# Raw-engine kernel for the full block: complex attention, relative-position 16-head attention and top-4 MoE gate over 8 batches, hand-placed semaphores

A Trainium2 kernel in raw Bass, reviewed for correctness before it was run.

## The reference

~~~python
import numpy as np
import jax
import jax.numpy as jnp
def _softmax(x, axis=-1):
    return jax.nn.softmax(x, axis=axis)
def _gelu(x):
    return jax.nn.gelu(x, approximate=True)
def _silu(x):
    return jax.nn.silu(x)
def _sigmoid(x):
    return jax.nn.sigmoid(x)
def _layernorm(x, axis=-1, eps=1e-05):
    m = jnp.mean(x, axis=axis, keepdims=True)
    v = jnp.var(x, axis=axis, keepdims=True)
    return (x - m) / jnp.sqrt(v + eps)
def _scatter_add(tgt, idx, src, axis=0):
    return tgt.at[idx].add(src)
def _segment_sum(src, seg, n):
    return jax.ops.segment_sum(src, seg, n)
kernel_name = 'mk_recurrent_d1_jaxref_r8_50cd53'
def setup_inputs(seed: int=0):
    np.random.seed(seed)
    _w = jnp.asarray
    def _L0_attn_setup():
        import math
        import jax, jax.numpy as jnp
        import numpy as np
        B, S, D = (4, 256, 128)
        def _complex_proj(x, W, b):
            p = jnp.einsum('bsd,ed->bse', x, W) + b
            p = p.reshape(*x.shape[:-1], x.shape[-1], 2)
            return (p[..., 0], p[..., 1])
        key = jax.random.key(seed)
        ks = jax.random.split(key, 9)
        sd = 1.0 / math.sqrt(D)
        return {'hidden_states': jax.random.normal(ks[0], (B, S, D), jnp.float32), 'Wq': jax.random.normal(ks[1], (2 * D, D), jnp.float32) * sd, 'bq': jax.random.normal(ks[2], (2 * D,), jnp.float32) * 0.01, 'Wk': jax.random.normal(ks[3], (2 * D, D), jnp.float32) * sd, 'bk': jax.random.normal(ks[4], (2 * D,), jnp.float32) * 0.01, 'Wv': jax.random.normal(ks[5], (2 * D, D), jnp.float32) * sd, 'bv': jax.random.normal(ks[6], (2 * D,), jnp.float32) * 0.01, 'Wo': jax.random.normal(ks[7], (D, 2 * D), jnp.float32) * sd, 'bo': jax.random.normal(ks[8], (D,), jnp.float32) * 0.01}
    _L0_attn_in = _L0_attn_setup()
    def _L0_ffn_setup():
        import jax, jax.numpy as jnp
        import numpy as np
        D = 128
        H = 16
        HD = D // H
        E = 32
        ES = 128
        K = 4
        B, S = (2, 128)
        ROPE_BASE = 10000.0
        def _layernorm(x, g, b):
            m = x.mean(-1, keepdims=True)
            v = ((x - m) ** 2).mean(-1, keepdims=True)
            return (x - m) * jax.lax.rsqrt(v + 1e-05) * g + b
        def _forward(src, wq, wk, wv, wp, wo, ln1_g, ln1_b, ln2_g, ln2_b, sel_w, keys, values):
            Bs, Ss, Ds = src.shape
            scale = 1.0 / jnp.sqrt(jnp.array(HD, dtype=src.dtype))
            x = _layernorm(src, ln1_g, ln1_b)
            q = (x @ wq).reshape(Bs, Ss, H, HD)
            k = (x @ wk).reshape(Bs, Ss, H, HD)
            v = (x @ wv).reshape(Bs, Ss, H, HD)
            pos = jnp.arange(Ss - 1, -Ss, -1, dtype=src.dtype)
            inv_freq = 1.0 / ROPE_BASE ** (jnp.arange(0, Ds, 2, dtype=src.dtype) / Ds)
            ang = pos[:, None] * inv_freq[None, :]
            pe = jnp.concatenate([jnp.sin(ang), jnp.cos(ang)], axis=-1)
            p = (pe @ wp).reshape(2 * Ss - 1, H, HD)
            ac = jnp.einsum('bihd,bjhd->bhij', q, k)
            bd_full = jnp.einsum('bihd,phd->bhip', q, p)
            rel = jnp.arange(Ss)[:, None] - jnp.arange(Ss)[None, :] + (Ss - 1)
            bd = bd_full[:, :, jnp.arange(Ss)[:, None], rel]
            att = jax.nn.softmax((ac + bd) * scale, axis=-1)
            attn_out = jnp.einsum('bhij,bjhd->bihd', att, v).reshape(Bs, Ss, Ds) @ wo
            src = src + attn_out
            x2 = _layernorm(src, ln2_g, ln2_b)
            sel = jax.nn.sigmoid(x2 @ sel_w)
            scores, idx = jax.lax.top_k(sel, K)
            gate = (jax.nn.one_hot(idx, E, dtype=sel.dtype) * scores[..., None]).sum(-2)
            h = jax.nn.relu(jnp.einsum('bsd,edh->bseh', x2, keys))
            moe_out = jnp.einsum('bseh,ehd,bse->bsd', h, values, gate)
            return src + moe_out
        key = jax.random.key(seed)
        ks = jax.random.split(key, 10)
        std_scale = np.sqrt(2.0 / 18)
        w_std = std_scale / np.sqrt(D)
        return {'src': jax.random.normal(ks[0], (B, S, D), jnp.float32), 'wq': jax.random.normal(ks[1], (D, H * HD), jnp.float32) * w_std, 'wk': jax.random.normal(ks[2], (D, H * HD), jnp.float32) * w_std, 'wv': jax.random.normal(ks[3], (D, H * HD), jnp.float32) * w_std, 'wp': jax.random.normal(ks[4], (D, H * HD), jnp.float32) * w_std, 'wo': jax.random.normal(ks[5], (H * HD, D), jnp.float32) * w_std, 'ln1_g': jnp.ones((D,), jnp.float32), 'ln1_b': jnp.zeros((D,), jnp.float32), 'ln2_g': jnp.ones((D,), jnp.float32), 'ln2_b': jnp.zeros((D,), jnp.float32), 'sel_w': jax.random.normal(ks[6], (D, E), jnp.float32) / np.sqrt(D), 'keys': jax.random.normal(ks[7], (E, D, ES), jnp.float32) * w_std, 'values': jax.random.normal(ks[8], (E, ES, D), jnp.float32) * (std_scale / np.sqrt(ES))}
    _L0_ffn_in = _L0_ffn_setup()
    _d = {'L0_attn_hidden_states': _L0_attn_in['hidden_states'], 'L0_attn_Wq': _L0_attn_in['Wq'], 'L0_attn_bq': _L0_attn_in['bq'], 'L0_attn_Wk': _L0_attn_in['Wk'], 'L0_attn_bk': _L0_attn_in['bk'], 'L0_attn_Wv': _L0_attn_in['Wv'], 'L0_attn_bv': _L0_attn_in['bv'], 'L0_attn_Wo': _L0_attn_in['Wo'], 'L0_attn_bo': _L0_attn_in['bo'], 'L0_ffn_wq': _L0_ffn_in['wq'], 'L0_ffn_wk': _L0_ffn_in['wk'], 'L0_ffn_wv': _L0_ffn_in['wv'], 'L0_ffn_wp': _L0_ffn_in['wp'], 'L0_ffn_wo': _L0_ffn_in['wo'], 'L0_ffn_ln1_g': _L0_ffn_in['ln1_g'], 'L0_ffn_ln1_b': _L0_ffn_in['ln1_b'], 'L0_ffn_ln2_g': _L0_ffn_in['ln2_g'], 'L0_ffn_ln2_b': _L0_ffn_in['ln2_b'], 'L0_ffn_sel_w': _L0_ffn_in['sel_w'], 'L0_ffn_keys': _L0_ffn_in['keys'], 'L0_ffn_values': _L0_ffn_in['values']}
    _x0 = _d['L0_attn_hidden_states']
    _d['L0_attn_hidden_states'] = jax.random.normal(jax.random.fold_in(jax.random.key(seed), 1), (8, 512, 128), dtype=_x0.dtype)
    del _x0
    return _d
def reference(L0_attn_hidden_states, L0_attn_Wq, L0_attn_bq, L0_attn_Wk, L0_attn_bk, L0_attn_Wv, L0_attn_bv, L0_attn_Wo, L0_attn_bo, L0_ffn_wq, L0_ffn_wk, L0_ffn_wv, L0_ffn_wp, L0_ffn_wo, L0_ffn_ln1_g, L0_ffn_ln1_b, L0_ffn_ln2_g, L0_ffn_ln2_b, L0_ffn_sel_w, L0_ffn_keys, L0_ffn_values):
    def _L0_attn_ref(hidden_states, Wq, bq, Wk, bk, Wv, bv, Wo, bo):
        import math
        import jax, jax.numpy as jnp
        import numpy as np
        B, S, D = (4, 256, 128)
        def _complex_proj(x, W, b):
            p = jnp.einsum('bsd,ed->bse', x, W) + b
            p = p.reshape(*x.shape[:-1], x.shape[-1], 2)
            return (p[..., 0], p[..., 1])
        dim = hidden_states.shape[-1]
        qr, qi = _complex_proj(hidden_states, Wq, bq)
        kr, ki = _complex_proj(hidden_states, Wk, bk)
        vr, vi = _complex_proj(hidden_states, Wv, bv)
        scale = 1.0 / math.sqrt(dim)
        scores = (jnp.einsum('bsd,btd->bst', qr, kr) + jnp.einsum('bsd,btd->bst', qi, ki)) * scale
        w = jax.nn.softmax(scores, axis=-1)
        o_r = jnp.einsum('bst,btd->bsd', w, vr)
        o_i = jnp.einsum('bst,btd->bsd', w, vi)
        out = jnp.stack([o_r, o_i], axis=-1).reshape(*hidden_states.shape[:-1], 2 * dim)
        return jnp.einsum('bse,de->bsd', out, Wo) + bo
    def _L0_ffn_ref(src, wq, wk, wv, wp, wo, ln1_g, ln1_b, ln2_g, ln2_b, sel_w, keys, values):
        import jax, jax.numpy as jnp
        import numpy as np
        D = 128
        H = 16
        HD = D // H
        E = 32
        ES = 128
        K = 4
        B, S = (2, 128)
        ROPE_BASE = 10000.0
        def _layernorm(x, g, b):
            m = x.mean(-1, keepdims=True)
            v = ((x - m) ** 2).mean(-1, keepdims=True)
            return (x - m) * jax.lax.rsqrt(v + 1e-05) * g + b
        def _forward(src, wq, wk, wv, wp, wo, ln1_g, ln1_b, ln2_g, ln2_b, sel_w, keys, values):
            Bs, Ss, Ds = src.shape
            scale = 1.0 / jnp.sqrt(jnp.array(HD, dtype=src.dtype))
            x = _layernorm(src, ln1_g, ln1_b)
            q = (x @ wq).reshape(Bs, Ss, H, HD)
            k = (x @ wk).reshape(Bs, Ss, H, HD)
            v = (x @ wv).reshape(Bs, Ss, H, HD)
            pos = jnp.arange(Ss - 1, -Ss, -1, dtype=src.dtype)
            inv_freq = 1.0 / ROPE_BASE ** (jnp.arange(0, Ds, 2, dtype=src.dtype) / Ds)
            ang = pos[:, None] * inv_freq[None, :]
            pe = jnp.concatenate([jnp.sin(ang), jnp.cos(ang)], axis=-1)
            p = (pe @ wp).reshape(2 * Ss - 1, H, HD)
            ac = jnp.einsum('bihd,bjhd->bhij', q, k)
            bd_full = jnp.einsum('bihd,phd->bhip', q, p)
            rel = jnp.arange(Ss)[:, None] - jnp.arange(Ss)[None, :] + (Ss - 1)
            bd = bd_full[:, :, jnp.arange(Ss)[:, None], rel]
            att = jax.nn.softmax((ac + bd) * scale, axis=-1)
            attn_out = jnp.einsum('bhij,bjhd->bihd', att, v).reshape(Bs, Ss, Ds) @ wo
            src = src + attn_out
            x2 = _layernorm(src, ln2_g, ln2_b)
            sel = jax.nn.sigmoid(x2 @ sel_w)
            scores, idx = jax.lax.top_k(sel, K)
            gate = (jax.nn.one_hot(idx, E, dtype=sel.dtype) * scores[..., None]).sum(-2)
            h = jax.nn.relu(jnp.einsum('bsd,edh->bseh', x2, keys))
            moe_out = jnp.einsum('bseh,ehd,bse->bsd', h, values, gate)
            return src + moe_out
        return _forward(src, wq, wk, wv, wp, wo, ln1_g, ln1_b, ln2_g, ln2_b, sel_w, keys, values)
    x = L0_attn_hidden_states
    xn = _layernorm(x, axis=-1)
    s = _L0_attn_ref(xn, L0_attn_Wq, L0_attn_bq, L0_attn_Wk, L0_attn_bk, L0_attn_Wv, L0_attn_bv, L0_attn_Wo, L0_attn_bo)
    g = _silu(_L0_ffn_ref(xn, L0_ffn_wq, L0_ffn_wk, L0_ffn_wv, L0_ffn_wp, L0_ffn_wo, L0_ffn_ln1_g, L0_ffn_ln1_b, L0_ffn_ln2_g, L0_ffn_ln2_b, L0_ffn_sel_w, L0_ffn_keys, L0_ffn_values))
    x = x + s * g
    return x
_drawn_inputs = setup_inputs
def setup_inputs(seed=0):
    import zlib
    import numpy as np
    out = dict(_drawn_inputs(seed))
    spreads = {'L0_ffn_ln1_g': (1.0, 0.6),
     'L0_ffn_ln1_b': (0.0, 0.8),
     'L0_ffn_ln2_g': (1.0, 0.6),
     'L0_ffn_ln2_b': (0.0, 0.8)}
    factors = {'L0_attn_bq': 8.0,
     'L0_attn_bk': 8.0,
     'L0_attn_bv': 6.788,
     'L0_attn_bo': 8.0,
     'L0_ffn_wq': 8.0,
     'L0_ffn_wk': 8.0,
     'L0_ffn_wv': 8.0,
     'L0_ffn_wp': 8.0,
     'L0_ffn_wo': 8.0,
     'L0_ffn_sel_w': 3.184,
     'L0_ffn_keys': 3.617,
     'L0_ffn_values': 3.003}
    for name, (base, spread) in spreads.items():
        noise = np.random.default_rng([zlib.crc32(name.encode()), seed]).standard_normal(out[name].shape)
        drawn = base * np.exp(spread * noise) if base else spread * noise
        out[name] = jnp.asarray(drawn.astype(out[name].dtype))
    for name, factor in factors.items():
        out[name] = (out[name] * factor).astype(out[name].dtype)
    return out
~~~

## The kernel

A first version; none has passed the check yet.

The kernel computes `x + s * silu(ffn)` for all eight batches in a per-engine loop, with every dependency written as a semaphore wait of the form `b * per[name] + k`. The relative-position term becomes 118 rotated sin/cos features, with the 20 lowest frequencies replaced by 15 interpolation nodes, so each head's score is one 127-row contraction that also carries the key product and the row maximum. Those contractions use float32r hi/lo pairs to keep fp32 accuracy. A tick schedule interleaves main attention, guard maxima, head scores, exponentials and PV products over eight PSUM banks.

~~~python
from contextlib import ExitStack
import concourse.bass as bass
from concourse import mybir
F32 = mybir.dt.float32
FR = mybir.dt.float32r
U32 = mybir.dt.uint32
ALU = mybir.AluOpType
ACT = mybir.ActivationFunctionType
X = mybir.AxisListType.X
P = 128
B, S = 8, 512
T = S // P
H, HD = 16, 8
E, TOPK = 32, 4
NF = 59
RF = 2 * NF
RQ = RF + HD
RK = RQ + 1
QH = 4
NQ = H // QH
USLOTS = 3
PSLOTS = 8
EPS = 1e-5
HEAD_SCALE = float(HD) ** -0.5
MAIN_SCALE = float(P) ** -0.5
GUARD_AT = 6
SCORE_AT = 27
NT = H * T
TICKS = SCORE_AT + NT + 10
MAIN_GUARD, MAIN_ROW, MAIN_SCORE, MAIN_OUT = 0, 4, 11, 20
def position_constants():
    import numpy as np
    freq = 1.0 / 10000.0 ** (np.arange(0, P, 2) / P)
    keep = 44
    n = NF - keep
    nodes2 = freq[keep] ** 2 * (1 + np.cos((2 * np.arange(n) + 1) * np.pi / (2 * n))) / 2
    nodes = np.sqrt(nodes2)
    low = freq[keep:]
    lag = np.array([[np.prod([(f * f - nodes2[m]) / (nodes2[k] - nodes2[m]) for m in range(n) if m != k])
                     for f in low] for k in range(n)])
    span = np.zeros((P, 2 * NF))
    for k in range(keep):
        span[k, k] = span[P // 2 + k, NF + k] = 1.0
    span[keep:P // 2, keep:NF] = (lag * low[None, :] / nodes[:, None]).T
    span[P // 2 + keep:, NF + keep:] = lag.T
    f = np.concatenate([freq[:keep], nodes])
    at = f[:, None] * np.arange(S)[None, :]
    sin, cos = np.sin(at), np.cos(at)
    swapped = np.concatenate([span[:, NF:], span[:, :NF]], axis=1)
    f32 = np.float32
    return {
        "c_span": np.concatenate([span, swapped], axis=1).astype(f32),
        "c_cos": np.concatenate([cos, cos]).astype(f32),
        "c_sin": np.concatenate([sin, -sin]).astype(f32),
        "c_key": np.concatenate([sin, cos]).astype(f32),
        "c_ident": np.eye(P, dtype=f32),
        "c_pick": np.concatenate([np.eye(E), np.eye(E)]).astype(f32),
        "c_iota": np.tile(np.arange(E, dtype=f32), (P, TOPK)),
    }
def build(nc, x, Wq, bq, Wk, bk, Wv, bv, Wo, bo, wq, wk, wv, wp, wo, ln1_g, ln1_b, ln2_g, ln2_b,
          sel_w, keys, values, c_span, c_cos, c_sin, c_key, c_ident, c_pick, c_iota, out):
    spill = nc.dram_tensor("spill", (4, P, S), F32, kind="Internal").ap()
    spill_w = nc.dram_tensor("spill_w", (2, P, 2 * RF), F32, kind="Internal").ap()
    spill_row = nc.dram_tensor("spill_row", (NQ, QH * T, P), F32, kind="Internal").ap()
    spill_main = nc.dram_tensor("spill_main", (T, P), F32, kind="Internal").ap()
    with ExitStack() as ctx:
        def sb(name, shape, dt=F32):
            return ctx.enter_context(nc.sbuf_tensor(name, shape, dt))
        def ps(name, shape, dt=F32):
            return ctx.enter_context(nc.psum_tensor(name, shape, dt))
        def sem(name):
            return ctx.enter_context(nc.semaphore(name))
        ident = sb("ident", [P, P])
        prob = sb("prob", [P, PSLOTS, S])
        key_table = prob[0:RF, 0, :]
        halves = [prob[:, 1 + n // 2, (n % 2) * 2 * P:(n % 2 + 1) * 2 * P] for n in range(6)]
        WqA, WkA, WvA, WoT = (v.rearrange("p (c n) -> p c n", c=2) for v in halves[0:4])
        WoA, span = halves[4], halves[5][:, 0:2 * RF]
        wpF, bo_row = prob[:, 4, 0:P], prob[:, 4, P:2 * P]
        biasA = sb("biasA", [P, 3, 2])
        wqk = sb("wqk", [P, P])
        wvo = sb("wvo", [P, P + 1])
        y_bias = sb("y_bias", [P, 1])
        bqbk = sb("bqbk", [P, 1])
        out_bias = sb("out_bias", [P, P])
        wqF, wkF, wvF, woF = (sb(n, [P, P]) for n in ("wqF", "wkF", "wvF", "woF"))
        selF = sb("selF", [P, E])
        lnF = sb("lnF", [P, 4])
        keysF = sb("keysF", [P, E, P])
        valsF = sb("valsF", [P, E, P])
        cosT = sb("cosT", [RF, S])
        sinT = sb("sinT", [RF, S])
        pick32 = sb("pick32", [2 * E, E])
        pick = sb("pick", [2 * E, E], FR)
        iota = sb("iota", [P, TOPK, E])
        w_hi = sb("w_hi", [P, 2 * RF], FR)
        w_lo = sb("w_lo", [P, 2 * RF], FR)
        turn_w = sb("turn_w", [P, NQ, 2 * RF], FR)
        xin = sb("xin", [P, T, P])
        xres = sb("xres", [P, T, P])
        xn = sb("xn", [P, T, P])
        zn = sb("zn", [P, T, P])
        stats = sb("stats", [P, T, 6])
        mv = sb("mv", [P, T, 2])
        rstd = sb("rstd", [P, T])
        var_eps = sb("var_eps", [P, T])
        minus_half = sb("minus_half", [P, T])
        xnT = sb("xnT", [P, S])
        xfT = sb("xfT", [P, S])
        yT = sb("yT", [P, S])
        vmain = sb("vmain", [P, T, P + 1])
        cmain = sb("cmain", [P, T])
        turn_q = sb("turn_q", [P, NQ, S], FR)
        vhead = sb("vhead", [P, T, H * (HD + 1) + 32])
        u_hi = sb("u_hi", [P, USLOTS, QH, S], FR)
        u_lo = sb("u_lo", [P, USLOTS, QH, S], FR)
        q_hi, q_lo, k_hi, k_lo = (u_hi[:, USLOTS - 1, n, :] for n in range(4))
        k_hi4 = sb("k_hi4", [P, USLOTS, QH, S], FR)
        k_lo4 = sb("k_lo4", [P, USLOTS, QH, S], FR)
        rot_a = sb("rot_a", [RF, 2, S])
        rot_b = sb("rot_b", [RF, 2, S])
        rowmax = sb("rowmax", [P, 2, QH * T])
        rowmaxT = sb("rowmaxT", [QH * T, 2, P], FR)
        mmax = sb("mmax", [P, 3, T])
        mainrowT = sb("mainrowT", [T, P])
        mainrow = sb("mainrow", [1, S])
        ones_row = sb("ones_row", [1, P])
        smain = sb("smain", [P, T, P])
        rmain = sb("rmain", [P, T])
        oT = sb("oT", [P, S])
        rhead = sb("rhead", [P, T, QH])
        attn = sb("attn", [P, T, H, HD])
        attnT = oT
        src2 = xnT[:, :].rearrange("p (t d) -> p t d", t=T)
        x2T = xfT
        sel = sb("sel", [P, T, E])
        selx = sb("selx", [P, T, E])
        top = sb("top", [P, T, 8])
        topi = sb("topi", [P, T, 8], U32)
        topf = sb("topf", [P, T, 8])
        hit = yT[:, :].rearrange("p (t k e) -> p t k e", t=T, k=TOPK)
        gate = sb("gate", [P, T, E])
        gateT = u_hi[0:2 * E, USLOTS - 1, 0, :]
        hrelu, hgate = prob[:, 0:2, :], prob[:, 2:5, :]
        moeT = oT
        ps_turn = ps("ps_turn", [P, 2, S])
        ps_guard = ps("ps_guard", [P, 2, S])
        ps_score = ps("ps_score", [P, 2, S])
        ps_acc = ps("ps_acc", [P, 2, S])
        acc, mis = ps_acc[:, 0, :], ps_acc[:, 1, :]
        names = ("w_in x_in setup_pe setup_dve w_spilled w_turned dve_order xn_ready z_ready xnT_ps zT_ps xnT_ready "
                 "xfT_ready proj_ps proj_hi proj_done y_ready qk_spilled q_turned kq0 kq1 kq2 kq3 turn_ps rot_done "
                 "u_sum u_hi_done u_lo_done guard_ps max_done maxT_ps maxT_done row_out row_in score_ps exp_done pv_done "
                 "oT_done oTT_ps attn_done mg_ps mmax_done mmaxT_ps mmaxT_done mainrow_out mainrow_in main_done attnT_ps "
                 "attnT_ready wo_ps src2_ready z2T_ps x2T_ready logit_ps logit_ready esel_done gate_ready gateT_ps gateT_hi gateT_done "
                 "hid_ps relu_done gsel_ps hg_done moe_done moeT_ready moeTT_ps var_ready var_eps rstd_ready final_ready silu_in esig_done batch_done stored half_set x_free memset_done").split()
        s = {n: sem(n) for n in names}
        s_kq = [s[f"kq{i}"] for i in range(NQ)]
        per = dict(x_in=16, dve_order=None, xn_ready=1, z_ready=1, xnT_ps=1, zT_ps=1, xnT_ready=1, xfT_ready=1,
                   proj_ps=5, proj_hi=2, proj_done=3, y_ready=1, qk_spilled=64, q_turned=16 * 12, kq=64,
                   turn_ps=2 * H, rot_done=2 * H, u_sum=H, u_hi_done=H, u_lo_done=H, guard_ps=NT, max_done=NT,
                   maxT_ps=NQ, maxT_done=NQ, row_in=16 * NQ, row_out=16 * NQ, mainrow_out=16, score_ps=NT + T, exp_done=NT + T, pv_done=NQ * T + T,
                   oT_done=NQ, oTT_ps=NQ, attn_done=NQ, mg_ps=T, mmax_done=T + 1, mmaxT_ps=1, mmaxT_done=1,
                   mainrow_in=16, main_done=1, attnT_ps=1, attnT_ready=1, wo_ps=1, src2_ready=1, z2T_ps=1,
                   x2T_ready=1, logit_ps=1, logit_ready=1, esel_done=1, gate_ready=1, gateT_ps=1, gateT_hi=1, gateT_done=1,
                   hid_ps=E, relu_done=E, gsel_ps=E, hg_done=E, moe_done=E, moeT_ready=1, moeTT_ps=1,
                   final_ready=1, var_ready=3, var_eps=3, rstd_ready=3, silu_in=1, esig_done=1, batch_done=1, stored=16, x_free=1)
        NLINK = 22
        per["dve_order"] = NLINK
        NW = 30 * 16
        block = ctx.enter_context(nc.Block())
        def main_slot(jb):
            return jb
        def bank_of(n):
            return n % 2
        def pslot(n):
            return (n + T) % PSLOTS
        @block.sync
        def _(eng):
            def load(dst, src):
                eng.dma_start(dst, src).then_inc(s["w_in"], 16)
            eng.dma_start(xin[:, :, :], x[0].rearrange("(t p) d -> p t d", p=P)).then_inc(s["x_in"], 16)
            for dst, src in ((WqA, Wq), (WkA, Wk), (WvA, Wv)):
                load(dst[:, :, :], src.rearrange("(c p) d -> p c d", p=P))
            load(WoA, Wo)
            load(ident[:, :], c_ident)
            for n, src in enumerate((bq, bk, bv)):
                for c in range(2):
                    load(biasA[:, n, c:c + 1], src.rearrange("(c p o) -> c p o", c=2, o=1)[c])
            load(bo_row, bo.partition_broadcast(P))
            for dst, src in ((wqF, wq), (wkF, wk), (wvF, wv), (woF, wo), (selF, sel_w)):
                load(dst[:, :], src)
            for n, src in enumerate((ln1_g, ln1_b, ln2_g, ln2_b)):
                load(lnF[:, n:n + 1], src.rearrange("(p o) -> p o", o=1))
            load(wpF, wp)
            load(span, c_span)
            load(cosT[:, :], c_cos)
            load(sinT[:, :], c_sin)
            load(key_table, c_key)
            load(pick32[:, :], c_pick)
            load(iota[:, :, :], c_iota.rearrange("p (k e) -> p k e", k=TOPK))
            load(keysF[:, :, :], keys.rearrange("e d h -> d e h"))
            load(valsF[:, :, :], values.rearrange("e h d -> h e d"))
            eng.wait_ge(s["setup_dve"], 6)
            eng.dma_start(spill_w[0], w_hi[:, :].bitcast(F32)).then_inc(s["w_spilled"], 16)
            eng.dma_start(spill_w[1], w_lo[:, :].bitcast(F32)).then_inc(s["w_spilled"], 16)
            eng.wait_ge(s["w_spilled"], 32)
            for g in range(QH):
                for r, part in enumerate((0, 0, 1)):
                    src = spill_w[part].rearrange("(q g d) n -> g d q n", g=QH, d=HD)[g]
                    eng.dma_start(turn_w[32 * g + HD * r:32 * g + HD * (r + 1), :, :].bitcast(F32), src)\
                       .then_inc(s["w_turned"], 16)
            def batch(b):
                def wait(name, k):
                    eng.wait_ge(s[name], b * per[name] + k)
                def guard_row(q):
                    wait("maxT_done", q + 1)
                    eng.dma_start(spill_row[q], rowmaxT[:, q % 2, :].bitcast(F32)).then_inc(s["row_out"], 16)
                    wait("row_out", 16 * (q + 1))
                    eng.dma_start(u_hi[RQ:RK, q % USLOTS, :, :].bitcast(F32),
                                  spill_row[q].rearrange("(o g t) i -> o g (t i)", o=1, g=QH)).then_inc(s["row_in"], 16)
                wait("proj_done", 2)
                for n, src in enumerate((q_hi, q_lo, k_hi, k_lo)):
                    eng.dma_start(spill[n], src.bitcast(F32)).then_inc(s["qk_spilled"], 16)
                wait("qk_spilled", 64)
                for g in range(QH):
                    for r, part in enumerate((0, 1, 0)):
                        src = spill[part].rearrange("(q g d) i -> g d q i", g=QH, d=HD)[g]
                        eng.dma_start(turn_q[32 * g + HD * r:32 * g + HD * (r + 1), :, :].bitcast(F32), src)\
                           .then_inc(s["q_turned"], 16)
                for q in range(NQ):
                    if q == 1:
                        wait("mmaxT_done", 1)
                        eng.dma_start(spill_main, mainrowT[:, :]).then_inc(s["mainrow_out"], 16)
                        wait("mainrow_out", 16)
                        eng.dma_start(mainrow[:, :], spill_main.rearrange("(o t) i -> o (t i)", o=1))\
                           .then_inc(s["mainrow_in"], 16)
                    if q == USLOTS:
                        guard_row(0)
                        guard_row(1)
                        wait("score_ps", T + 16 * (q - USLOTS + 1))
                    for dst, part in ((u_hi, 0), (u_lo, 1), (k_hi4, 2), (k_lo4, 3)):
                        src = spill[part].rearrange("(q g d) i -> q d g i", g=QH, d=HD)[q]
                        eng.dma_start(dst[RF:RQ, q % USLOTS, :, :].bitcast(F32), src).then_inc(s_kq[q], 16)
                guard_row(2)
                guard_row(3)
            def load_x(b):
                eng.dma_start(xin[:, :, :], x[b].rearrange("(t p) d -> p t d", p=P)).then_inc(s["x_in"], 16)
            def store(b):
                eng.wait_ge(s["batch_done"], b + 1)
                eng.dma_start(out[b].rearrange("(t p) d -> p t d", p=P), zn[:, :, :]).then_inc(s["stored"], 16)
            with eng.Fori(0, B - 1) as b:
                batch(b)
                eng.wait_ge(s["x_free"], b + 1)
                load_x(b + 1)
                store(b)
            batch(B - 1)
            store(B - 1)
            eng.wait_ge(s["stored"], 16 * B)
        @block.tensor
        def _(eng):
            mm, tr = eng.matmul, eng.transpose
            eng.wait_ge(s["w_in"], NW)
            for c in range(2):
                tr(ps_turn[:, 0, c * P:(c + 1) * P], WoA[:, c * P:(c + 1) * P], ident[:, :])
            tail = mm(ps_turn[:, 1, 0:2 * RF], wpF, span, start=True, stop=True)
            tail.then_inc(s["setup_pe"], 1)
            eng.wait_ge(s["setup_dve"], 1)
            for c in range(2):
                mm(ps_score[:, 0, 0:P], WqA[:, c, :], WkA[:, c, :], start=c == 0, stop=c == 1)
            for c in range(2):
                mm(ps_score[:, 1, 0:P], WvA[:, c, :], WoT[:, c, :], start=c == 0, stop=c == 1)
            for c in range(2):
                mm(ps_guard[:, 0, 0:1], WkA[:, c, :], biasA[:, 0, c:c + 1], start=c == 0, stop=c == 1)
            for c in range(2):
                mm(ps_guard[:, 1, 0:1], WqA[:, c, :], biasA[:, 1, c:c + 1], start=c == 0, stop=c == 1)
            for c in range(2):
                mm(mis[:, 0:1], biasA[:, 0, c:c + 1].to_broadcast([P, P]), biasA[:, 1, c:c + 1],
                   start=c == 0, stop=c == 1)
            for c in range(2):
                tail = mm(acc[:, 0:P], biasA[:, 2, c:c + 1].to_broadcast([P, P]), WoT[:, c, :],
                          start=c == 0, stop=c == 1)
            tail.then_inc(s["setup_pe"], 1)
            eng.wait_ge(s["setup_dve"], 12)
            eng.wait_ge(s["w_turned"], 12 * 16)
            with eng.Fori(0, B) as b:
                def wait(name, k):
                    eng.wait_ge(s[name], b * per[name] + k)
                wait("xn_ready", 1)
                wait("batch_done", 0)
                for t in range(T):
                    tail = tr(mis[:, t * P:(t + 1) * P], xn[:, t, :], ident[:, :])
                tail.then_inc(s["xnT_ps"], 1)
                wait("z_ready", 1)
                for t in range(T):
                    tail = tr(ps_turn[:, 0, t * P:(t + 1) * P], zn[:, t, :], ident[:, :])
                tail.then_inc(s["zT_ps"], 1)
                wait("xfT_ready", 1)
                mm(ps_score[:, 0, :], wqF[:, :], xfT[:, :], start=True, stop=True).then_inc(s["proj_ps"], 1)
                mm(ps_score[:, 1, :], wkF[:, :], xfT[:, :], start=True, stop=True).then_inc(s["proj_ps"], 1)
                wait("xnT_ready", 1)
                mm(ps_turn[:, 1, :], wqk[:, :], xnT[:, :], start=True, stop=True).then_inc(s["proj_ps"], 1)
                for t in range(T):
                    tail = mm(ps_guard[:, t // 2, (t % 2) * (P + 1):(t % 2 + 1) * (P + 1)],
                              xnT[:, t * P:(t + 1) * P], wvo[:, :], start=t % 2 == 0, stop=t % 2 == 1,
                              skip_group_check=True)
                tail.then_inc(s["proj_ps"], 1)
                for t in range(T):
                    tail = mm(acc[:, t * P:(t + 1) * P], xfT[:, t * P:(t + 1) * P], wvF[:, :],
                              start=t == 0, stop=t == T - 1, skip_group_check=True)
                tail.then_inc(s["proj_ps"], 1)
                for tick in range(TICKS):
                    m = tick - MAIN_GUARD
                    if 0 <= m < T:
                        if m == 0:
                            wait("y_ready", 1)
                            wait("proj_done", 3)
                        if m >= 2:
                            wait("mmax_done", m - 1)
                        mm(ps_score[:, m % 2, :], yT[:, m * P:(m + 1) * P], xnT[:, :],
                           start=True, stop=True).then_inc(s["mg_ps"], 1)
                    if tick == MAIN_ROW:
                        wait("mmax_done", T + 1)
                        tr(mis[0:T, 0:P], mmax[:, 2, :], ident[:, :]).then_inc(s["mmaxT_ps"], 1)
                    m = (tick - MAIN_SCORE)
                    if 0 <= m < 2 * T and m % 2 == 0:
                        jb = m // 2
                        if jb == 0:
                            wait("mainrow_in", 16)
                        if jb >= 2:
                            wait("exp_done", jb - 1)
                        mm(ps_score[:, jb % 2, :], xnT[:, jb * P:(jb + 1) * P], yT[:, :], start=True, stop=False)
                        mm(ps_score[:, jb % 2, :], ones_row[:, :], mainrow[:, :], start=False, stop=True)\
                            .then_inc(s["score_ps"], 1)
                    if 2 <= m < 2 * T + 2 and m % 2 == 0:
                        jb = m // 2 - 1
                        wait("exp_done", jb + 1)
                        for ib in range(T):
                            tail = mm(ps_acc[:, ib // 2, (ib % 2) * (P + 1):(ib % 2 + 1) * (P + 1)],
                                      prob[:, main_slot(jb), ib * P:(ib + 1) * P], vmain[:, jb, :],
                                      start=jb == 0 and ib % 2 == 0, stop=jb == T - 1 and ib % 2 == 1,
                                      skip_group_check=True)
                        tail.then_inc(s["pv_done"], 1)
                    if tick % 4 == 0 and tick // 4 < H:
                        h = tick // 4
                        g = h % QH
                        if h == 0:
                            wait("q_turned", 12 * 16)
                        if h >= 1:
                            wait("rot_done", 2 * h - 1)
                        rows = slice(32 * g, 32 * g + 3 * HD)
                        mm(ps_turn[0:RF, 0, :], turn_w[rows, h // QH, 0:RF], turn_q[rows, h // QH, :],
                           start=True, stop=True).then_inc(s["turn_ps"], 1)
                        if h >= 1:
                            wait("rot_done", 2 * h)
                        mm(ps_turn[0:RF, 1, :], turn_w[rows, h // QH, RF:2 * RF], turn_q[rows, h // QH, :],
                           start=True, stop=True).then_inc(s["turn_ps"], 1)
                    n = tick - SCORE_AT
                    if 0 <= n < NT:
                        q, jb, g = n // 16, n // 4 % 4, n % 4
                        slot = q % USLOTS
                        if n % 16 == 0:
                            wait("u_lo_done", QH * (q + 1))
                            wait("row_in", 16 * (q + 1))
                        wait("exp_done", T + n - 1)
                        ko = slice(jb * P, (jb + 1) * P)
                        o = ps_score[:, bank_of(n), :]
                        mm(o, k_hi4[0:RK, slot, g, ko], u_hi[0:RK, slot, g, :], start=True, stop=False)
                        mm(o, k_hi4[0:RK, slot, g, ko], u_lo[0:RK, slot, g, :], start=False, stop=False)
                        mm(o, k_lo4[0:RK, slot, g, ko], u_hi[0:RK, slot, g, :], start=False, stop=True)\
                            .then_inc(s["score_ps"], 1)
                    n = tick - GUARD_AT
                    if 0 <= n < NT:
                        h, ib = n // T, n % T
                        q, g = h // QH, h % QH
                        if ib == 0:
                            wait("u_hi_done", h + 1)
                        if n % 16 == 0:
                            eng.wait_ge(s_kq[q], b * per["kq"] + 64)
                        if n >= 2:
                            wait("max_done", n - 1)
                        mm(ps_guard[:, n % 2, :], u_hi[0:RQ, q % USLOTS, g, ib * P:(ib + 1) * P],
                           k_hi4[0:RQ, q % USLOTS, g, :], start=True, stop=True).then_inc(s["guard_ps"], 1)
                    n = tick - GUARD_AT - 16
                    if n >= 0 and n % 16 == 0 and n // 16 < NQ:
                        q = n // 16
                        wait("max_done", 16 * (q + 1))
                        if q == 0:
                            wait("main_done", 1)
                        else:
                            wait("maxT_done", q)
                        if q >= 2:
                            wait("attn_done", q - 1)
                        tr(mis[0:QH * T, 0:P], rowmax[:, q % 2, :], ident[:, :]).then_inc(s["maxT_ps"], 1)
                    n = tick - SCORE_AT - 6
                    if n >= 0 and n % 4 == 0 and n // 4 < NQ * T:
                        m = n // 4
                        q, jb = m // T, m % T
                        wait("exp_done", T + 4 * (m + 1))
                        if jb == 0:
                            if q == 0:
                                wait("main_done", 1)
                            else:
                                wait("oT_done", q)
                        for g in range(QH):
                            c = (QH * q + g) * (HD + 1)
                            tail = mm(acc[32 * g:32 * g + 32, :], vhead[:, jb, c:c + 32],
                                      prob[:, pslot(4 * m + g), :], start=jb == 0, stop=jb == T - 1)
                        tail.then_inc(s["pv_done"], 1)
                    n = tick - SCORE_AT - 21
                    if n >= 0 and n % 16 == 0 and n // 16 < NQ:
                        q = n // 16
                        wait("oT_done", q + 1)
                        wait("maxT_done", min(q + 2, NQ))
                        wait("attn_done", q)
                        for t in range(T):
                            tail = tr(mis[:, t * P:(t + 1) * P], oT[:, t * P:(t + 1) * P], ident[:, :])
                        tail.then_inc(s["oTT_ps"], 1)
                wait("attn_done", NQ)
                for t in range(T):
                    tail = tr(mis[:, t * P:(t + 1) * P], attn[:, t, :, :].rearrange("p h d -> p (h d)"), ident[:, :])
                tail.then_inc(s["attnT_ps"], 1)
                wait("attnT_ready", 1)
                for t in range(T):
                    tail = mm(acc[:, t * P:(t + 1) * P], attnT[:, t * P:(t + 1) * P], woF[:, :],
                              start=t == 0, stop=t == T - 1, skip_group_check=True)
                tail.then_inc(s["wo_ps"], 1)
                wait("src2_ready", 1)
                for t in range(T):
                    tail = tr(mis[:, t * P:(t + 1) * P], zn[:, t, :], ident[:, :])
                tail.then_inc(s["z2T_ps"], 1)
                wait("x2T_ready", 1)
                for t in range(T):
                    tail = mm(acc[:, t * E:(t + 1) * E], x2T[:, t * P:(t + 1) * P], selF[:, :],
                              start=t == 0, stop=t == T - 1, skip_group_check=True)
                tail.then_inc(s["logit_ps"], 1)
                def hidden(e):
                    if e >= 2:
                        wait("relu_done", e - 1)
                    mm(ps_score[:, e % 2, :], keysF[:, e, :], x2T[:, :], start=True, stop=True)\
                        .then_inc(s["hid_ps"], 1)
                hidden(0)
                hidden(1)
                wait("gate_ready", 1)
                for t in range(T):
                    tail = tr(mis[0:E, t * P:(t + 1) * P], gate[:, t, :], ident[:, :])
                tail.then_inc(s["gateT_ps"], 1)
                wait("gateT_done", 1)
                for e in range(E + 2):
                    if e < E:
                        if e >= 2:
                            hidden(e)
                            wait("hg_done", e - 1)
                        mm(ps_guard[:, e % 2, :], pick[:, e:e + 1].to_broadcast([2 * E, P]), gateT[:, :],
                           start=True, stop=True).then_inc(s["gsel_ps"], 1)
                    if e >= 2:
                        f = e - 2
                        wait("hg_done", f + 1)
                        if f == 0:
                            wait("esel_done", 1)
                        mm(acc, valsF[:, f, :], hgate[:, f % 3, :], start=f == 0, stop=f == E - 1)\
                            .then_inc(s["moe_done"], 1)
                wait("moeT_ready", 1)
                for t in range(T):
                    tail = tr(mis[:, t * P:(t + 1) * P], moeT[:, t * P:(t + 1) * P], ident[:, :])
                tail.then_inc(s["moeTT_ps"], 1)
        @block.vector
        def _(eng):
            V = eng
            def setup(ins):
                ins.then_inc(s["setup_dve"], 1)
            V.memset(k_hi4[96:P, :, :, :].bitcast(F32), 1.0).then_inc(s["memset_done"], 1)
            V.memset(k_lo4[96:P, :, :, :].bitcast(F32), 0.0).then_inc(s["memset_done"], 1)
            V.memset(u_lo[96:P, :, :, :].bitcast(F32), 0.0).then_inc(s["memset_done"], 1)
            V.memset(vhead[:, :, :], 1.0).then_inc(s["memset_done"], 1)
            V.memset(vmain[:, :, :], 1.0).then_inc(s["memset_done"], 1)
            V.memset(ones_row[:, :], 1.0).then_inc(s["memset_done"], 1)
            V.wait_ge(s["memset_done"], 6)
            V.wait_ge(s["w_in"], NW)
            V.wait_ge(s["setup_pe"], 1)
            setup(V.tensor_copy(WoT[:, :, :], ps_turn[:, 0, 0:2 * P].rearrange("p (c n) -> p c n", c=2)))
            setup(V.tensor_copy(w_hi[:, :], ps_turn[:, 1, 0:2 * RF]))
            setup(V.tensor_copy(k_hi4[0:RF, 0, 0, :], key_table))
            setup(V.tensor_copy(pick[:, :], pick32[:, :]))
            V.wait_ge(s["setup_dve"], 4)
            setup(V.tensor_tensor(w_lo[:, :], ps_turn[:, 1, 0:2 * RF], w_hi[:, :].bitcast(F32), ALU.subtract))
            setup(V.tensor_tensor(k_lo4[0:RF, 0, 0, :], key_table, k_hi4[0:RF, 0, 0, :].bitcast(F32),
                                  ALU.subtract))
            V.wait_ge(s["setup_dve"], 6)
            for i in range(1, USLOTS * QH):
                V.tensor_copy(k_hi4[0:RF, i // QH, i % QH, :], k_hi4[0:RF, 0, 0, :].bitcast(F32))
                V.tensor_copy(k_lo4[0:RF, i // QH, i % QH, :], k_lo4[0:RF, 0, 0, :].bitcast(F32))
            V.wait_ge(s["setup_pe"], 2)
            setup(V.tensor_copy(wqk[:, :], ps_score[:, 0, 0:P]))
            setup(V.tensor_copy(wvo[:, 0:P], ps_score[:, 1, 0:P]))
            setup(V.tensor_copy(y_bias[:, :], ps_guard[:, 0, 0:1]))
            setup(V.tensor_copy(wvo[:, P:P + 1], ps_guard[:, 1, 0:1]))
            setup(V.tensor_copy(bqbk[:, :], mis[:, 0:1]))
            setup(V.tensor_tensor(out_bias[:, :], acc[:, 0:P], bo_row, ALU.add))
            V.wait_ge(s["setup_dve"], 12)
            with eng.Fori(0, B) as b:
                def wait(name, k):
                    eng.wait_ge(s[name], b * per[name] + k)
                links = [0]
                norms = [0]
                def link(ins):
                    links[0] += 1
                    ins.then_inc(s["dve_order"], 1)
                    wait("dve_order", links[0])
                def normalise(dst, src, done):
                    for t in range(T):
                        i = V.bn_stats(stats[:, t, :], src[:, t, :])
                    link(i)
                    for t in range(T):
                        i = V.bn_aggr(mv[:, t, :], stats[:, t, :])
                    i.then_inc(s["var_ready"], 1)
                    norms[0] += 1
                    wait("rstd_ready", norms[0])
                    for t in range(T):
                        i = V.tensor_scalar(dst[:, t, :], src[:, t, :], mv[:, t, 0:1], rstd[:, t:t + 1],
                                            ALU.subtract, ALU.mult)
                    i.then_inc(s[done], 1)
                wait("x_in", 16)
                wait("batch_done", 0)
                normalise(xn, xin, "xn_ready")
                wait("xn_ready", 1)
                wait("stored", 0)
                normalise(zn, xn, "z_ready")
                V.tensor_copy(xres[:, :, :], xin[:, :, :]).then_inc(s["x_free"], 1)
                wait("zT_ps", 1)
                V.tensor_scalar(xfT[:, :], ps_turn[:, 0, :], lnF[:, 0:1], lnF[:, 1:2], ALU.mult, ALU.add)\
                    .then_inc(s["xfT_ready"], 1)
                for n, (lo, hi) in enumerate(((q_lo, q_hi), (k_lo, k_hi))):
                    wait("proj_hi", n + 1)
                    V.tensor_tensor(lo, ps_score[:, n, :], hi.bitcast(F32), ALU.subtract)\
                        .then_inc(s["proj_done"], 1)
                wait("proj_ps", 4)
                for c in range(2):
                    pv = ps_guard[:, c, 0:2 * (P + 1)].rearrange("p (t n) -> p t n", t=2)
                    V.tensor_copy(vmain[:, 2 * c:2 * c + 2, 0:P], pv[:, :, 0:P])
                    i = V.tensor_scalar(cmain[:, 2 * c:2 * c + 2], pv[:, :, P], bqbk[:, 0:1], None, ALU.add)
                link(i)
                wait("proj_ps", 5)
                V.tensor_copy(vhead[:, :, 0:H * (HD + 1)].rearrange("p t (h c) -> p t h c", h=H)[:, :, :, 0:HD],
                              acc.rearrange("p (t h c) -> p t h c", t=T, h=H)).then_inc(s["proj_done"], 1)
                for tick in range(TICKS):
                    m = tick - MAIN_GUARD
                    if 0 <= m < T:
                        wait("mg_ps", m + 1)
                        V.tensor_reduce(mmax[:, 0, m:m + 1], ps_score[:, m % 2, :], X, ALU.max)\
                            .then_inc(s["mmax_done"], 1)
                    if tick == T - 1:
                        wait("mmax_done", T)
                        link(V.tensor_tensor(mmax[:, 1, :], mmax[:, 0, :], cmain[:, :], ALU.add))
                        V.tensor_tensor(mmax[:, 2, :], cmain[:, :], mmax[:, 1, :], ALU.subtract)\
                            .then_inc(s["mmax_done"], 1)
                    if tick == MAIN_OUT:
                        wait("pv_done", T)
                        for c in range(2):
                            pa = ps_acc[:, c, 0:2 * (P + 1)].rearrange("p (t n) -> p t n", t=2)
                            i = V.reciprocal(rmain[:, 2 * c:2 * c + 2], pa[:, :, P])
                        link(i)
                        for t in range(T):
                            o = (t % 2) * (P + 1)
                            i = V.scalar_tensor_tensor(smain[:, t, :], ps_acc[:, t // 2, o:o + P], rmain[:, t:t + 1],
                                                       out_bias[:, :], ALU.mult, ALU.add)
                        i.then_inc(s["main_done"], 1)
                    n = tick - GUARD_AT
                    if 0 <= n < NT:
                        q = n // 16
                        if n % 16 == 0 and q >= 2:
                            wait("maxT_ps", q - 1)
                        wait("guard_ps", n + 1)
                        V.tensor_reduce(rowmax[:, q % 2, n % 16:n % 16 + 1], ps_guard[:, n % 2, :], X, ALU.max)\
                            .then_inc(s["max_done"], 1)
                    if tick % 4 == 0 and tick // 4 < H:
                        h = tick // 4
                        if h >= 2:
                            wait("u_lo_done", h - 1)
                        wait("turn_ps", 2 * h + 1)
                        V.tensor_tensor(rot_a[:, h % 2, :], ps_turn[0:RF, 0, :], cosT[:, :], ALU.mult)\
                            .then_inc(s["rot_done"], 1)
                        wait("turn_ps", 2 * h + 2)
                        V.tensor_tensor(rot_b[:, h % 2, :], ps_turn[0:RF, 1, :], sinT[:, :], ALU.mult)\
                            .then_inc(s["rot_done"], 1)
                    n = tick - SCORE_AT - 22
                    if n >= 0 and n % 16 == 0 and n // 16 < NQ:
                        q = n // 16
                        wait("oTT_ps", q + 1)
                        pt = mis.rearrange("p (t g r) -> p t g r", t=T, g=QH)
                        link(V.reciprocal(rhead[:, :, :], pt[:, :, :, HD]))
                        V.tensor_tensor(attn[:, :, QH * q:QH * q + QH, :], pt[:, :, :, 0:HD],
                                        rhead[:, :, :].unsqueeze(3).to_broadcast([P, T, QH, HD]), ALU.mult)\
                            .then_inc(s["attn_done"], 1)
                wait("wo_ps", 1)
                link(V.tensor_tensor(src2[:, :, :], acc.rearrange("p (t d) -> p t d", t=T), xn[:, :, :], ALU.add))
                normalise(zn, src2, "src2_ready")
                wait("z2T_ps", 1)
                V.tensor_scalar(x2T[:, :], mis, lnF[:, 2:3], lnF[:, 3:4], ALU.mult, ALU.add)\
                    .then_inc(s["x2T_ready"], 1)
                wait("logit_ps", 1)
                V.tensor_scalar(selx[:, :, :], acc[:, 0:T * E].rearrange("p (t e) -> p t e", t=T), -87.0, None,
                                ALU.max).then_inc(s["logit_ready"], 1)
                wait("esel_done", 1)
                link(V.tensor_scalar(selx[:, :, :], sel[:, :, :], 1.0, None, ALU.add))
                link(V.reciprocal(sel[:, :, :], selx[:, :, :]))
                for t in range(T):
                    i = V.max(top[:, t, :], sel[:, t, :])
                link(i)
                for t in range(T):
                    i = V.max_index(topi[:, t, :], top[:, t, :], sel[:, t, :])
                link(i)
                link(V.tensor_copy(topf[:, :, :], topi[:, :, :]))
                for t in range(T):
                    i = V.tensor_tensor(hit[:, t, :, :], iota[:, :, :],
                                        topf[:, t, 0:TOPK].unsqueeze(2).to_broadcast([P, TOPK, E]), ALU.is_equal)
                link(i)
                link(V.tensor_reduce(selx[:, :, :], hit[:, :, :, :].rearrange("p t k e -> p t e k"), X, ALU.add))
                V.tensor_tensor(gate[:, :, :], sel[:, :, :], selx[:, :, :], ALU.mult).then_inc(s["gate_ready"], 1)
                wait("gateT_hi", 1)
                V.tensor_tensor(gateT[E:2 * E, :], mis[0:E, :], gateT[0:E, :].bitcast(F32), ALU.subtract)\
                    .then_inc(s["gateT_done"], 1)
                for e in range(E):
                    wait("relu_done", e + 1)
                    wait("gsel_ps", e + 1)
                    if e >= 3:
                        wait("moe_done", e - 2)
                    V.tensor_tensor(hgate[:, e % 3, :], ps_guard[:, e % 2, :], hrelu[:, e % 2, :], ALU.mult)\
                        .then_inc(s["hg_done"], 1)
                wait("moeTT_ps", 1)
                V.tensor_tensor(xn[:, :, :], mis.rearrange("p (t d) -> p t d", t=T), src2[:, :, :], ALU.add)\
                    .then_inc(s["final_ready"], 1)
                wait("final_ready", 1)
                V.tensor_scalar(attn[:, :, :, :].rearrange("p t h d -> p t (h d)"), xn[:, :, :], -87.0, None, ALU.max)\
                    .then_inc(s["silu_in"], 1)
                link(V.tensor_tensor(src2[:, :, :], xn[:, :, :], smain[:, :, :], ALU.mult))
                wait("esig_done", 1)
                link(V.tensor_scalar(smain[:, :, :], zn[:, :, :], 1.0, None, ALU.add))
                link(V.reciprocal(xn[:, :, :], smain[:, :, :]))
                link(V.tensor_tensor(smain[:, :, :], src2[:, :, :], xn[:, :, :], ALU.mult))
                V.tensor_tensor(zn[:, :, :], smain[:, :, :], xres[:, :, :], ALU.add).then_inc(s["batch_done"], 1)
                assert links[0] == NLINK, links[0]
        @block.scalar
        def _(eng):
            with eng.Fori(0, B) as b:
                def wait(name, k):
                    eng.wait_ge(s[name], b * per[name] + k)
                wait("xnT_ps", 1)
                eng.activation(xnT[:, :], mis, ACT.Copy).then_inc(s["xnT_ready"], 1)
                for n, hi in enumerate((q_hi, k_hi)):
                    wait("proj_ps", n + 1)
                    eng.activation(hi, ps_score[:, n, :], ACT.Copy).then_inc(s["proj_hi"], 1)
                wait("proj_ps", 3)
                eng.activation(yT[:, :], ps_turn[:, 1, :], ACT.Identity, bias=y_bias[:, 0:1]).then_inc(s["y_ready"], 1)
                for tick in range(TICKS):
                    if tick == MAIN_ROW:
                        wait("mmaxT_ps", 1)
                        eng.activation(mainrowT[:, :], mis[0:T, 0:P], ACT.Copy).then_inc(s["mmaxT_done"], 1)
                    m = tick - MAIN_SCORE
                    if 0 <= m < 2 * T and m % 2 == 0:
                        jb = m // 2
                        wait("score_ps", jb + 1)
                        eng.activation(prob[:, main_slot(jb), :], ps_score[:, jb % 2, :], ACT.Exp, scale=MAIN_SCALE)\
                            .then_inc(s["exp_done"], 1)
                    n = tick - SCORE_AT
                    if 0 <= n < NT:
                        m = n // 4
                        wait("score_ps", T + n + 1)
                        if n % 4 == 0:
                            wait("pv_done", T if m < 2 else T + m - 1)
                        eng.activation(prob[:, pslot(n), :], ps_score[:, bank_of(n), :], ACT.Exp, scale=HEAD_SCALE)\
                            .then_inc(s["exp_done"], 1)
                    if tick % 4 == 2 and tick // 4 < H:
                        h = tick // 4
                        q = h // QH
                        wait("u_sum", h + 1)
                        if q >= USLOTS:
                            wait("score_ps", T + 16 * (q - USLOTS + 1))
                        eng.activation(u_hi[0:RF, q % USLOTS, h % QH, :], rot_a[:, h % 2, :], ACT.Copy)\
                            .then_inc(s["u_hi_done"], 1)
                    n = tick - GUARD_AT - 16
                    if n >= 0 and n % 16 == 0 and n // 16 < NQ:
                        q = n // 16
                        wait("maxT_ps", q + 1)
                        if q >= 2:
                            wait("row_in", 16 * (q - 1))
                        eng.activation(rowmaxT[:, q % 2, :], mis[0:QH * T, 0:P], ACT.Copy, scale=-1.0)\
                            .then_inc(s["maxT_done"], 1)
                    n = tick - SCORE_AT - 20
                    if n >= 0 and n % 16 == 0 and n // 16 < NQ:
                        q = n // 16
                        wait("pv_done", T + T * (q + 1))
                        if q >= 1:
                            wait("oTT_ps", q)
                        eng.activation(oT[:, :], acc, ACT.Copy).then_inc(s["oT_done"], 1)
                wait("attnT_ps", 1)
                eng.activation(attnT[:, :], mis, ACT.Copy).then_inc(s["attnT_ready"], 1)
                wait("logit_ready", 1)
                eng.activation(sel[:, :, :], selx[:, :, :], ACT.Exp, scale=-1.0)\
                    .then_inc(s["esel_done"], 1)
                for e in range(E):
                    if e == 2:
                        wait("gateT_ps", 1)
                        eng.activation(gateT[0:E, :], mis[0:E, :], ACT.Copy).then_inc(s["gateT_hi"], 1)
                    wait("hid_ps", e + 1)
                    if e >= 2:
                        wait("hg_done", e - 1)
                    eng.activation(hrelu[:, e % 2, :], ps_score[:, e % 2, :], ACT.Relu).then_inc(s["relu_done"], 1)
                wait("moe_done", E)
                eng.activation(moeT[:, :], acc, ACT.Copy).then_inc(s["moeT_ready"], 1)
                wait("silu_in", 1)
                eng.activation(zn[:, :, :], attn[:, :, :, :].rearrange("p t h d -> p t (h d)"), ACT.Exp, scale=-1.0).then_inc(s["esig_done"], 1)
        @block.gpsimd
        def _(eng):
            eng.memset(minus_half[:, :], -0.5).then_inc(s["half_set"], 1)
            eng.wait_ge(s["half_set"], 1)
            with eng.Fori(0, B) as b:
                def wait(name, k):
                    eng.wait_ge(s[name], b * per[name] + k)
                def add(h):
                    wait("rot_done", 2 * h + 2)
                    eng.tensor_tensor(rot_a[:, h % 2, :], rot_a[:, h % 2, :], rot_b[:, h % 2, :], ALU.add)\
                       .then_inc(s["u_sum"], 1)
                def low(h):
                    q = h // QH
                    wait("u_hi_done", h + 1)
                    if q >= USLOTS:
                        wait("score_ps", T + 16 * (q - USLOTS + 1))
                    eng.tensor_tensor(u_lo[0:RF, q % USLOTS, h % QH, :], rot_a[:, h % 2, :],
                                      u_hi[0:RF, q % USLOTS, h % QH, :].bitcast(F32), ALU.subtract)\
                       .then_inc(s["u_lo_done"], 1)
                def root(n):
                    wait("var_ready", n + 1)
                    eng.tensor_scalar(var_eps[:, :], mv[:, :, 1], EPS, None, ALU.add).then_inc(s["var_eps"], 1)
                    wait("var_eps", n + 1)
                    eng.tensor_tensor(rstd[:, :], var_eps[:, :], minus_half[:, :], ALU.pow)\
                       .then_inc(s["rstd_ready"], 1)
                root(0)
                root(1)
                add(0)
                for h in range(H):
                    if h + 1 < H:
                        add(h + 1)
                    low(h)
                root(2)
_INS = ['L0_attn_hidden_states', 'L0_attn_Wq', 'L0_attn_bq', 'L0_attn_Wk', 'L0_attn_bk', 'L0_attn_Wv', 'L0_attn_bv',
        'L0_attn_Wo', 'L0_attn_bo', 'L0_ffn_wq', 'L0_ffn_wk', 'L0_ffn_wv', 'L0_ffn_wp', 'L0_ffn_wo', 'L0_ffn_ln1_g',
        'L0_ffn_ln1_b', 'L0_ffn_ln2_g', 'L0_ffn_ln2_b', 'L0_ffn_sel_w', 'L0_ffn_keys', 'L0_ffn_values']
_CONSTS = ["c_span", "c_cos", "c_sin", "c_key", "c_ident", "c_pick", "c_iota"]
def kernel(**inputs):
    import numpy as _np
    import concourse.bacc as _bacc
    from concourse import mybir as _mybir
    from concourse.bass_utils import run_bass_kernel_spmd as _run
    nc = _bacc.Bacc("TRN2", target_bir_lowering=False, num_devices=1)
    arrays, args = {}, []
    tables = position_constants()
    for name in _INS + _CONSTS:
        a = _np.ascontiguousarray(inputs[name] if name in inputs else tables[name])
        arrays[f"in_{name}_dram"] = a
        args.append(nc.dram_tensor(f"in_{name}_dram", a.shape, _mybir.dt.from_np(a.dtype), kind="ExternalInput").ap())
    args.append(nc.dram_tensor("out_0_dram", (B, S, P), F32, kind="ExternalOutput").ap())
    build(nc, *args)
    r = _run(nc, [arrays], core_ids=[0])
    return r.results[0]["out_0_dram"]
~~~

## The check

The check is the build for the chip, then a run in the instruction-level simulator with its race detector on. The run must end, and the outputs must be finite and agree with the reference within bounds. The ways it can end:

A. it passes
B. a data race: two accesses to the same memory (SBUF, PSUM or DRAM) that nothing orders, a PSUM bank conflict among them
C. a semaphore race: a wait that different increments can meet, or an increment or clear that is not ordered with a wait and can change what the wait sees
D. deadlock or hang: instructions wait on each other for ever, whether the build finds the cycle, the simulator stops, or the run times out
E. NaN or inf turns up in an output or on the way
F. wrong values: finite, but they differ from the reference by more than the check allows
G. a read of memory that was never written or still holds another tile's data, or an access out of bounds
H. the build refuses the kernel: no space, an operand or instruction that the hardware rules do not allow, or a check of the builder such as low-precision accumulation
I. the chip stops the program with an error

## The review, before the run

**Algebra and layouts.** `wqk`, `y_bias`, `cmain` and `out_bias` reproduce q·k with biases and the output projection; the interleaved real and imaginary parts need only the 256-wide sum. The position index reduces to j − i. `c_cos`, `c_sin`, `c_key` and the swapped half of `c_span` give the angle-difference identity with correct signs. `turn_w` parts (0,0,1) against `turn_q` parts (0,1,0) give hi·hi + hi·lo + lo·hi. Row 126 is 1 in `k_hi4`, 0 in `k_lo4` and `u_lo`, and −max in `u_hi`. `rowmax` column `n % 16` is g·4+ib, matching `"(o g t) i -> o g (t i)"`.

**Counts.** There are 30 `w_in` loads against `NW`. The links add up to 22. `score_ps` and `exp_done` are 68 per batch, `pv_done` 20 and `row_in` 64. All agree with `per`. The last scheduled event is tick 97, below `TICKS` = 101.

**DMA semaphores.** `row_in` deserves suspicion because four transfers share it and the PE waits at 16, 32, 48 and 64. Transfer q+1 needs `maxT_done` q+2, which follows the PE transpose at tick 38+16q. The PE passed the `row_in` wait for q at tick 27+16q. No two transfers can therefore meet one wait. ACT's `wait("row_in", 16 * (q - 1))` is already satisfied when reached. The other shared counters are waited on at their full total only.

**PSUM.**
- `ps_guard`: matmul n waits `max_done` n−1, so bank n%2 has been reduced.
- `ps_score`: `wait("exp_done", T + n - 1)` covers exp n−2.
- `ps_turn`: `rot_done` 2h−1 and 2h guard banks 0 and 1.
- `mis`: its head-phase uses fall at ticks 22, 38, 48, 54, 64, 70, 80 and 96. Each waits for the previous reader through `maxT_done` or `attn_done`.
- `acc`: a new q waits `oT_done` q.
- The four head groups start in separate quadrants, so their `start` flags do not clear one another. The Trainium skill's PSUM page gives the zero region as bank × written quadrants. Column-packed groups set `start` only on the first write.

**SBUF reuse.** `q_hi`, `q_lo`, `k_hi` and `k_lo` live in `u_hi` slot 2. Sync waits for all 64 `qk_spilled` before kq2 loads there, and ACT's writes follow through `q_turned`. Slot 0 is reused for q=3 only after `score_ps` reaches T+16, on sync, ACT and GpSimd alike. `prob` slots wait `pv_done` T+m−1. `rot_a` reuse waits `u_lo_done` h−1, which also implies ACT's read. `zn` waits `stored`, and `xin` waits `x_free`. The aliases `src2`, `hit`, `gateT`, `moeT` and `x2T` all follow their last PE reader.

**Deadlock.** GpSimd runs `add(h+1)` before `low(h)`. `rot` h+1 needs only `low(h-1)`, so this does not close a cycle. Sync blocks on `guard_row(1)` (tick 38) and score n=15 (tick 42) before loading kq3, which the PE needs at tick 54. `guard_row(2)` needs tick 54's transpose, which follows that load.

**Uninitialised reads.** The head PV reads up to `vhead` column 167 of 176, all memset. The guard reads 126 rows and the score 127, all written. Neither reads row 127.

**Space and operands.** The tensors total about 210,500 bytes per partition. The skill's SBUF page puts usable space near 208 KiB (212,992), so padding still fits, narrowly. PSUM is exactly eight banks. Vector instructions take at most one PSUM tensor. GpSimd touches no PSUM. Patterns have at most three free dimensions. Float32r outputs start at partition 0. The least certain build points are float32r with a zero-step stationary (`pick[:, e:e+1].to_broadcast`), 24-row operands at partition 96, and `ALU.pow` on GpSimd.

**Numerics.** Exponents are bounded by the guard maximum and by the −87 clamps. Dropped lo·lo terms are tiny. The real exposure is the fourth/fifth expert choice over 4096 tokens: sigmoid values near 1 are coarse, so a near tie could flip an expert. A rough estimate is well under one flip.

The place deserving least trust is the float32r operand legality, followed by top-k near ties.

A 64%, B 6%, C 4%, D 3%, E 1%, F 9%, G 2%, H 10%, I 1%.

Forecast: A.

## The result

The version passed the check.

## Why

The check ran the build, the simulator and the race detector, and all passed. No earlier try and no run with a part left out is shown. The orderings below are read from the code, and every slip named is not run.

**Score banks.** Head score n writes bank n % 2. `wait("exp_done", T + n - 1)` admits it only once exp n−2 has read that bank. At n = 0 the count is T−1 = 3, which covers main score 2, the last user of bank 0. With one fewer, the matmul could overwrite the bank while ScalarE still reads it.

**Probability slots.** Slot `(n + T) % PSLOTS` repeats every two groups of four. `wait("pv_done", T if m < 2 else T + m - 1)` counts the T main PVs and group m−2. Group 0 takes slots 4 to 7 and group 1 takes the main slots 0 to 3. From group 2 on, the score wait orders the same pair: the tensor engine issues PV m−2 at tick 25 + 4m and score 4m at tick 27 + 4m, and its matmuls complete in program order. A count one lower on `pv_done` would therefore not by itself free the slot early.

**Feature slots.** Head group 3 returns to slot 0. Sync, ScalarE and GpSimd each wait for `T + 16 * (q - USLOTS + 1)` = 20 on `score_ps`, after which all 16 scores of group 0 are finished. On sync the wait carries the order: without it the loads could follow `guard_row(1)`, which needs only tick 38, and race with the scores up to tick 42. On ScalarE the exp of score 23, earlier in tick 50, has already waited for a higher `score_ps` count, and GpSimd's `u_hi_done` wait follows ScalarE's write, so there the wait restates an order that already holds.

**Shared DMA semaphore.** `row_in` is waited on at partial values. Transfer q+1 needs the transpose at tick 38 + 16q, and the tensor engine has already passed the wait for q at tick 27 + 16q. Two transfers therefore never fill one count. The four `s_kq` semaphores keep the `kq` loads apart, since groups 1 and 2 are issued without waiting for the group before them to land.

**Bank `mis`.** Its head-phase uses fall at ticks 22, 38, 48, 54, 64, 70, 80 and 96. For q of 2 or more the maxima transpose waits on `attn_done` q−1. The output transpose waits on `maxT_done` at `min(q + 2, NQ)`. For the output transpose of q = 3 the reader immediately before is the previous attention read, named by `wait("attn_done", q)`; the other waits here each name the reader immediately before.

**Accumulation flags.** Main PV packs two groups into a bank and starts only on `jb == 0 and ib % 2 == 0`. The second group finds its bits cleared and overwrites. The head groups all start in one bank, but at `acc[32 * g:32 * g + 32, :]`, in separate quadrants. The Trainium skill's "PSUM — Partial Sum Buffer" gives the cleared region as bank by written quadrants. In main PV a start on each packed column group would clear its neighbour's bits, and the neighbour's next matmul would overwrite its sum instead of adding.

**No cycle.** `guard_row(1)` needs tick 38 and the `score_ps` wait needs tick 42. The group 3 loads follow, and the tensor engine first needs them at tick 54. GpSimd runs `add(h+1)` before `low(h)`. The rotation for h+1 waits for `low(h-1)` and not for `low(h)`, through `wait("u_lo_done", h - 1)` taken with its own index.

**Numerics.** The guard maximum comes from one hi·hi product and is approximate. Row 126 of `k_hi4` is 1 and that of `k_lo4` and `u_lo` is 0. Every key of a query therefore gets the same shift, which cancels against the denominator from the ones column of `vhead`.

**Space.** The named tensors come to 210,468 bytes per partition, roughly 2 KB under the about 208 KiB that the skill's "SBUF — State Buffer" leaves.

The evidence does not settle the numeric margin. Nor does it show how near the fourth and fifth experts came to a tie, or which float32r rules the builder enforces beyond accepting these uses.

## On a chip

No chip run is shown. The Trainium skill's "ScalarE: Activation LUTs" reports measured `exp` errors of up to 165 ULP. The float32r products and `ALU.pow` on GpSimd also remain untested there; nothing shown covers their accuracy.

## The review in hindsight

The forecast was right. The deciding step was tying each reuse of a buffer or bank to a counted wait. The tick arithmetic for `row_in` matters most: it shows transfer q+1 cannot begin before the wait for q has passed, which answers the partial-count suspicion. The same method cleared `mis` and the slot 0 reuse.

At least three statements are false. "The other shared counters are waited on at their full total only" overlooks `row_out`, which sync waits on at `16 * (q + 1)`; it is safe because each wait comes before the next `row_out` transfer is issued. For `mis`, the use at tick 22 waits on `main_done`, not on `maxT_done` or `attn_done`. The third is "Float32r outputs start at partition 0". The instruction `V.tensor_tensor(gateT[E:2 * E, :], mis[0:E, :], gateT[0:E, :].bitcast(F32), ALU.subtract)` writes from partition 32 while its inputs start at partition 0. It breaks no rule shown, because its one SBUF input cannot disagree with a second. The operand audit skipped an instruction that shifts quadrants, and a search for row slices not starting at 0 would have found it.

The review gave the hidden score shift only as "−max". It did not say that the shift is approximate and harmless because it cancels. That is an omission and did not affect the forecast.

## What to carry to other kernels

In a hand-synchronised kernel, turn each wait into "which use of this slot has finished" with real indices, including the first trips where the previous user is another phase. Where several DMAs share a semaphore and a wait uses a partial total, it is enough to show that the later transfer cannot start before that wait has passed, or to give each its own semaphore. When accumulation groups share a PSUM bank, check start flags by bank and 32-partition quadrant.
